# A change to a kernel

A Trainium2 kernel in Tile. Each change is traced through the code before it is run; then its result is given, and at the end why.

## The kernel

This version passes the check below.

~~~python
from contextlib import ExitStack
from itertools import chain
import concourse.bass as bass
import concourse.tile as tile
from concourse import mybir
from concourse.masks import make_identity
from concourse._compat import with_exitstack
F32 = mybir.dt.float32
BF16 = mybir.dt.bfloat16
F16 = mybir.dt.float16
F32R = mybir.dt.float32r
AF = mybir.ActivationFunctionType
ALU = mybir.AluOpType
AX = mybir.AxisListType
LN_EPS = 1e-5
ATT_EPS = 1e-6
MIN_SCALE = 1e-12
BLK = 16
ONE = 2.0**-14
TO_512 = 2.0**32
SHORT = 1.0 - 2.0**-13
STEP = 2.0**12
DOWN = 1.0 - 3 * 2.0**-24
@with_exitstack
def kernel_body(
    ctx: ExitStack,
    tc: tile.TileContext,
    x: bass.AP,
    wq: bass.AP,
    bq: bass.AP,
    wk: bass.AP,
    bk: bass.AP,
    wv: bass.AP,
    bv: bass.AP,
    gamma: bass.AP,
    w_gate: bass.AP,
    w_up: bass.AP,
    w_down: bass.AP,
    out: bass.AP,
):
    nc = tc.nc
    B, C, L = x.shape
    FF = w_gate.shape[0]
    P = 128
    T = 2
    GT = T * P
    NG = C // GT
    N = B * NG
    KC = L // P
    NB = FF // 64
    HF = T * FF
    NIC = HF // P
    CB = P // BLK
    NS = NIC + T * L // P
    I32 = mybir.dt.int32
    U16 = mybir.dt.uint16
    ctx.enter_context(tc.manual_schedule())
    const = ctx.enter_context(tc.tile_pool(name="const", bufs=1))
    small = ctx.enter_context(tc.tile_pool(name="small", bufs=3))
    tok = ctx.enter_context(tc.tile_pool(name="tok", bufs=1))
    alg = ctx.enter_context(tc.tile_pool(name="alg", bufs=1))
    ps_tp = ctx.enter_context(tc.tile_pool(name="ps_tp", bufs=2, space=bass.MemoryType.PSUM))
    ps_gu = ctx.enter_context(tc.tile_pool(name="ps_gu", bufs=3, space=bass.MemoryType.PSUM))
    ps_od = ctx.enter_context(tc.tile_pool(name="ps_od", bufs=1, space=bass.MemoryType.PSUM))
    dram = ctx.enter_context(tc.tile_pool(name="dram", bufs=2, space=bass.MemoryType.DRAM))
    ps_at = ctx.enter_context(tc.tile_pool(name="ps_at", bufs=1, space=bass.MemoryType.PSUM))
    ps_gr = ctx.enter_context(tc.tile_pool(name="ps_gr", bufs=1, space=bass.MemoryType.PSUM))
    def group_of(t: bass.AP, n: int) -> bass.AP:
        b, g = divmod(n, NG)
        return t[b, g * GT : (g + 1) * GT, :].rearrange("(p t) d -> p t d", t=T)
    x_sb = {}
    def load_x(n: int):
        if n < N:
            xt = tok.tile([P, T, L], F32, tag="x", name=f"x_{n}", bufs=5)
            nc.sync.dma_start(xt, group_of(x, n))
            x_sb[n] = xt
    x_last = {}
    def reload_x(n: int, tag: str = "xl"):
        if 0 <= n < N:
            x_last[n] = tok.tile([P, T, L], F32, tag=tag, name=f"xl_{n}", bufs=2)
            nc.sync.dma_start(x_last[n], group_of(x, n))
    chunks = [(j0, min(4, NB - j0)) for j0 in range(0, NB, 4)]
    wgu_n = []
    load_x(0)
    for j0, nb in chunks:
        tag, bufs = ("h", 3) if len(wgu_n) < 2 else ("hqt", 1)
        w = tok.tile([P, HF], F32, tag=tag, name=f"wgu_n{j0}", bufs=bufs)
        rows = slice(j0 * 64, (j0 + nb) * 64)
        for p0, part, queue in ((0, w_gate, nc.sync if j0 else nc.scalar), (64, w_up, nc.sync)):
            queue.dma_start(
                w[p0 : p0 + 64, 0 : nb * L].rearrange("p (j k) -> p j k", k=L),
                part[rows, :].rearrange("(j p) k -> p j k", p=64),
            )
        wgu_n.append(w)
        load_x(len(wgu_n))
    wqk_n = const.tile([P, 2, KC, L], F32, tag="wqk_n", name="wqk_n")
    nc.sync.dma_start(wqk_n[:, 0], wq.rearrange("(t p) k -> p t k", p=P))
    nc.sync.dma_start(wqk_n[:, 1], wk.rearrange("(t p) k -> p t k", p=P))
    wv_sb = const.tile([P, KC, L + 2], F32, tag="wv", name="wv_sb")
    for i in range(2):
        o = i * (P + 1)
        nc.sync.dma_start(
            wv_sb[:, :, o : o + P], wv[:, i * P : (i + 1) * P].rearrange("(t p) k -> p t k", p=P)
        )
    bqk_col = const.tile([P, 2 * KC], F32, tag="bqk", name="bqk_col")
    nc.sync.dma_start(bqk_col[:, 0:KC], bq.rearrange("(c p) -> p c", p=P))
    nc.sync.dma_start(bqk_col[:, KC:], bk.rearrange("(c p) -> p c", p=P))
    nc.sync.dma_start(wv_sb[:, :, P], bv.rearrange("(c p) -> p c", p=P))
    gam = const.tile([P, 1], F32, tag="gam", name="gam")
    nc.sync.dma_start(gam, gamma.partition_broadcast(P))
    load_x(4)
    wd_n = tok.tile([P, NS * P], F32, tag="se", name="wd_n", bufs=2)[:, 0:HF]
    nc.sync.dma_start(
        wd_n.rearrange("p (t i) -> p t i", t=KC), w_down.rearrange("(t p) i -> p t i", p=P)
    )
    load_x(5)
    load_x(6)
    ident = const.tile([P, P], F32, tag="ident", name="ident")
    make_identity(nc, ident)
    nc.gpsimd.memset(wv_sb[:, :, L + 1 : L + 2], 1.0)
    xns = []
    for i in range(4):
        xn = const.tile([P, T, L + 1], F32, tag=f"xn{i}", name=f"xn{i}")
        nc.gpsimd.memset(xn[:, :, L : L + 1], 1.0)
        xns.append(xn)
    nc.scalar.activation(small.tile([P, 1], F32, tag="warm", name="warm"), ident[:, 0:1], AF.Silu)
    def largest(sc: bass.AP, src: bass.AP):
        nc.vector.tensor_reduce(
            sc, src.rearrange("p a (n k) -> p a n k", k=BLK), AX.X, ALU.max, apply_absolute_value=True
        )
    def inverse(sc: bass.AP, nm: str, turned=None) -> bass.AP:
        n = sc.shape[1]
        tag = "invw" if turned is None else "inv"
        inv = small.tile([P, NS * CB], F32, tag=tag, name=f"inv_{nm}", bufs=2)[:, 0:n]
        nc.vector.tensor_scalar(sc, sc, 1.0 / 6.0, MIN_SCALE, ALU.mult, ALU.max)
        if turned is None:
            nc.vector.reciprocal(inv, sc)
        else:
            nc.vector.reciprocal(inv.rearrange("p (g b) -> p g b", b=CB), turned)
        return inv
    def over(y: bass.AP, src: bass.AP, inv: bass.AP):
        a, n = src.shape[1], inv.shape[1]
        nc.vector.scalar_tensor_tensor(
            y.rearrange("p (a n k) -> p a n k", a=a, k=BLK),
            src.rearrange("p a (n k) -> p a n k", k=BLK),
            DOWN,
            inv.rearrange("p (a n) -> p a n", a=a).unsqueeze(3).to_broadcast([P, a, n // a, BLK]),
            ALU.mult,
            ALU.mult,
        )
    def scaled(src: bass.AP, y: bass.AP, nm: str, multiplier=nc.vector):
        a = src.shape[1]
        n = y.shape[1] // BLK
        sc = small.tile([P, NIC * CB], F32, tag="sch", name=f"sc_{nm}")[:, 0:n]
        largest(sc, src)
        inv = inverse(sc, nm)
        if multiplier is nc.vector:
            over(y, src, inv)
        else:
            nc.vector.tensor_scalar(inv, inv, DOWN, None, ALU.mult)
            multiplier.tensor_tensor(
                y.rearrange("p (a n k) -> p a n k", a=a, k=BLK),
                src.rearrange("p a (n k) -> p a n k", k=BLK),
                inv.rearrange("p (a n) -> p a n", a=a).unsqueeze(3).to_broadcast([P, a, n // a, BLK]),
                ALU.mult,
            )
        return sc, y, nm
    def short(y: bass.AP, nm: str):
        return short_part(grid_tile(y, nm), y, 0, y.shape[1])
    def grid_tile(y: bass.AP, nm: str):
        if nm[0] in "gd":
            t = tok.tile([P, NS * P], F32, tag="y", name=f"t_{nm}", bufs=1).bitcast(F16)
        elif nm == "h1":
            t = tok.tile([P, NS * P], F32, tag="se", name=f"t_{nm}", bufs=2).bitcast(F16)
        else:
            t = tok.tile([P, NS * P], F16, tag="t", name=f"t_{nm}", bufs=1)
        return t[:, 0 : y.shape[1]]
    def short_part(t: bass.AP, y: bass.AP, lo: int, hi: int):
        upper = y.bitcast(BF16).rearrange("p (f two) -> p f two", two=2)[:, :, 1]
        nc.scalar.activation(t[:, lo:hi], upper[:, lo:hi], AF.Copy, scale=ONE * (1.0 + 2.0**-8))
        return t
    def on_grid(t: bass.AP, nm: str):
        q = t.bitcast(U16)
        nc.vector.tensor_scalar(q, q, TO_512, -TO_512, ALU.add, ALU.add)
        return t
    def rounded(state, t) -> bass.AP:
        sc, y, nm = state
        q = on_grid(t, nm)
        nc.vector.tensor_tensor(
            y.rearrange("p (n k) -> p n k", k=BLK),
            q.rearrange("p (n k) -> p n k", k=BLK),
            sc.unsqueeze(2).to_broadcast([P, sc.shape[1], BLK]),
            ALU.mult,
        )
        return y
    def inv_sqrt_first(v: bass.AP, nm: str):
        shape = list(v.shape)
        y = small.tile(shape, F32, tag=f"isq_y{shape}", name=f"isq_y_{nm}")
        r = small.tile(shape, F32, tag=f"isq_r{shape}", name=f"isq_r_{nm}")
        nc.vector.tensor_scalar(y.bitcast(I32), v.bitcast(I32), 1, None, ALU.logical_shift_right)
        nc.vector.tensor_scalar(
            y.bitcast(I32), y.bitcast(I32), -1.0, float(0x5F3759DF), ALU.mult, ALU.add
        )
        return y, r
    def inv_sqrt_steps(dst: bass.AP, v: bass.AP, y: bass.AP, r: bass.AP):
        for i in range(3):
            nc.gpsimd.tensor_tensor(r, y, y, ALU.mult)
            nc.gpsimd.tensor_tensor(r, r, v, ALU.mult)
            nc.gpsimd.tensor_scalar(r, r, -0.5, 1.5, ALU.mult, ALU.add)
            nc.gpsimd.tensor_tensor(y if i < 2 else dst, y, r, ALU.mult)
    def inv_sqrt(dst: bass.AP, v: bass.AP, nm: str):
        y, r = inv_sqrt_first(v, nm)
        for i in range(3):
            nc.vector.tensor_tensor(r, y, y, ALU.mult)
            nc.vector.scalar_tensor_tensor(r, r, -0.5, v, ALU.mult, ALU.mult)
            nc.vector.scalar_tensor_tensor(y if i < 2 else dst, r, 1.5, y, ALU.add, ALU.mult)
    stats, xnt, xqt, hs, gates = {}, {}, {}, {}, {}
    grams, whole, ready = {}, {}, {}
    def statistics(*ns: int):
        ns = [n for n in ns if n < N]
        if not ns:
            return
        K = T * len(ns)
        mv = small.tile([P, 3 * T, 2], F32, tag="mv", name=f"mv_{ns[0]}")[:, 0:K, :]
        st = small.tile([P, 3 * T, 6], F32, tag="bn", name=f"bn_{ns[0]}", bufs=2)[:, 0:K, :]
        for i, n in enumerate(ns):
            for t in range(T):
                nc.vector.bn_stats(st[:, i * T + t, :], x_sb[n][:, t, :])
        for i in range(K):
            nc.vector.bn_aggr(mv[:, i, :], st[:, i, :])
        ve = small.tile([P, 3 * T], F32, tag="ve", name=f"ve_{ns[0]}", bufs=2)[:, 0:K]
        nc.vector.tensor_scalar(ve, mv[:, :, 1], LN_EPS, None, ALU.add)
        return ns, mv, ve, inv_sqrt_first(ve, f"ln{ns[0]}")
    pair = {}
    def sums_of(n: int):
        if n >= N:
            return
        if n % 2:
            pair["ns"] = []
            for tag in ("total", "minus", "square"):
                pair[tag] = small.tile([P, 2 * T], F32, tag=tag, name=f"{tag}_{n}", bufs=2)
        i = len(pair["ns"]) * T
        pair["ns"].append(n)
        total, minus, square = (pair[tag][:, i : i + T] for tag in ("total", "minus", "square"))
        xn = xns[n % len(xns)]
        for t in range(T):
            nc.scalar.activation(xn[:, t, 0:L], x_sb[n][:, t, :], AF.Copy, accum_out=total[:, t : t + 1])
            yield
        nc.scalar.activation(minus, total, AF.Copy, scale=-1.0 / L)
        for t in range(T):
            nc.scalar.activation(
                xn[:, t, 0:L],
                x_sb[n][:, t, :],
                AF.Square,
                bias=minus[:, t : t + 1],
                accum_out=square[:, t : t + 1],
            )
            yield
    def deviation_steps():
        ns = pair["ns"]
        K = T * len(ns)
        minus, square = pair["minus"][:, 0:K], pair["square"][:, 0:K]
        v, y, r, rstd, shift = (
            small.tile([P, 2 * T], F32, tag=f"{tag}p", name=f"{tag}p_{ns[0]}")[:, 0:K]
            for tag in ("ve", "isq_y", "isq_r", "rstd", "shift")
        )
        nc.vector.tensor_scalar(v, square, 1.0 / L, LN_EPS, ALU.mult, ALU.add)
        yield
        nc.vector.tensor_scalar(y.bitcast(I32), v.bitcast(I32), 1, None, ALU.logical_shift_right)
        yield
        nc.vector.tensor_scalar(
            y.bitcast(I32), y.bitcast(I32), -1.0, float(0x5F3759DF), ALU.mult, ALU.add
        )
        yield
        for i in range(3):
            nc.vector.tensor_tensor(r, y, y, ALU.mult)
            yield
            nc.vector.scalar_tensor_tensor(r, r, -0.5, v, ALU.mult, ALU.mult)
            yield
            nc.vector.scalar_tensor_tensor(y if i < 2 else rstd, r, 1.5, y, ALU.add, ALU.mult)
            yield
        nc.vector.tensor_tensor(shift, minus, rstd, ALU.mult)
        for i, n in enumerate(ns):
            part = slice(i * T, (i + 1) * T)
            stats[n] = rstd[:, part], shift[:, part]
    def deviations(state):
        if state is None:
            return
        ns, mv, ve, first = state
        K = T * len(ns)
        rstd = small.tile([P, 3 * T], F32, tag="rstd", name=f"rstd_{ns[0]}")[:, 0:K]
        shift = small.tile([P, 3 * T], F32, tag="shift", name=f"shift_{ns[0]}")[:, 0:K]
        nc.gpsimd.tensor_scalar(shift, mv[:, :, 0], -1.0, None, ALU.mult)
        inv_sqrt_steps(rstd, ve, *first)
        nc.gpsimd.tensor_tensor(shift, shift, rstd, ALU.mult)
        for i, n in enumerate(ns):
            part = slice(i * T, (i + 1) * T)
            stats[n] = rstd[:, part], shift[:, part]
    def normalize(n: int):
        if n >= N:
            return
        rstd, shift = stats.pop(n)
        for t in range(T):
            nc.scalar.activation(
                xns[n % len(xns)][:, t, 0:L],
                x_sb[n][:, t, :],
                AF.Identity,
                scale=rstd[:, t : t + 1],
                bias=shift[:, t : t + 1],
            )
    def evict(dst: bass.AP, src: bass.AP):
        nc.scalar.copy(dst, src)
    def evict_over_one(dst: bass.AP, src: bass.AP):
        nc.scalar.activation(dst, src, AF.Copy, scale=1.0 / ONE)
    def gram_step(n: int):
        if n >= N:
            return
        b, g = divmod(n, NG)
        if g == 0:
            grams[b] = ps_gr.tile([P, 512], F32, tag="gram", name=f"gram_{b}")
        xn = xns[n % len(xns)]
        for t in range(T):
            for c, o in ((0, 0), (1, L + 1)):
                nc.tensor.matmul(
                    grams[b][:, o : o + L + 1 - c * P],
                    xn[:, t, c * P : (c + 1) * P],
                    xn[:, t, c * P : L + 1],
                    start=(g == 0 and t == 0 and c == 0),
                    stop=(g == NG - 1 and t == T - 1),
                    skip_group_check=True,
                )
    def turn_xn(n: int):
        if n >= N:
            return
        xn = xns[n % len(xns)]
        tp = ps_tp.tile([P, 512], F32, tag="tp", name=f"tp_xn{n}")
        for c in range(KC):
            for t in range(T):
                o = c * GT + t * P
                nc.tensor.transpose(tp[:, o : o + P], xn[:, t, c * P : (c + 1) * P], ident)
        xt = tok.tile([P, KC, GT], F32, tag="xnt", name=f"xnt_{n}", bufs=10)
        evict(xt.rearrange("p c t -> p (c t)"), tp)
        xnt[n] = xt
    def tokens(n: int) -> bass.AP:
        return xns[n % len(xns)][:, :, 0:L]
    def scale_x(n: int):
        y = tok.tile([P, T * L], F32, tag="f", name=f"y_x{n}", bufs=2)
        return scaled(tokens(n), y, f"x{n}")
    SPLIT = 5, 5, 6
    def turn_xq(n: int, xq: bass.AP):
        tp = ps_tp.tile([P, 512], F32, tag="tp", name=f"tp_xq{n}")
        for o in range(0, T * L, P):
            nc.tensor.transpose(tp[:, o : o + P], xq[:, o : o + P], ident)
        xq = tok.tile([P, T, KC, P], F32, tag=f"xq{n % 3}", name=f"xqt_{n}", bufs=2)
        evict_over_one(xq.rearrange("p t c k -> p (t c k)"), tp)
        xqt[n] = None, None, None, xq
    scales, there_sc, spread_sc, turned = {}, {}, {}, {}
    def scale_h(n: int, m: int = N):
        ng = NS if m < N else NIC
        scales[n] = small.tile([P, NS * CB], F32, tag="scs", name=f"scs_{n}", bufs=2)[:, 0 : ng * CB]
        sc = scales[n].rearrange("p (b g) -> p g b", b=CB)
        src = hs.pop(n).rearrange("p (t f) -> p t f", t=T)
        largest(sc[:, 0:NIC, :], src)
        if m < N:
            largest(sc[:, NIC:, :], tokens(m))
        inv = inverse(scales[n], f"h{n}", sc)
        y = tok.tile([P, NS * P], F32, tag="y", name=f"y_h{n}", bufs=1)[:, 0 : ng * P]
        over(y[:, 0:HF], src, inv[:, 0 : NIC * CB])
        if m < N:
            over(y[:, HF:], tokens(m), inv[:, NIC * CB :])
        return y
    def turn_scales(key):
        sc = scales.pop(key)
        n = sc.shape[1]
        tp = ps_tp.tile([P, 512], F32, tag="tp", name=f"tp_sc{key}")
        nc.tensor.transpose(tp[0:n, 0:P], sc, ident)
        st = small.tile([P, P], F32, tag="sct", name=f"sct_{key}", bufs=2)
        evict_over_one(st[0:n, :], tp[0:n, 0:P])
        there = dram.tile([NS * CB, P], F32, tag="there", name=f"there_{key}")
        nc.sync.dma_start(there[0:n, :], st[0:n, :])
        there_sc[key] = there, n
    def spread_scales(key, tag: str = "se"):
        there, n = there_sc.pop(key)
        most = NS * P if tag == "se" else HF
        se = tok.tile([P, most], F32, tag=tag, name=f"se_{key}", bufs=2 if tag == "se" else 3)[:, 0 : n * BLK]
        nc.sync.dma_start(
            se,
            there[0:n, :]
            .rearrange("(b g) t -> b (g t)", b=CB)
            .unsqueeze(1)
            .to_broadcast([CB, BLK, n * BLK]),
        )
        spread_sc[key] = se
    def turn_q(n: int, q: bass.AP, tag: str = "qt"):
        F = q.shape[1]
        most = NS if tag == "qt" else NIC
        qt = tok.tile([P, most, P], F16, tag=tag, name=f"qt_{n}", bufs=2 if tag == "qt" else 3)
        nc.sync.dma_start_transpose(qt[:, 0 : F // P, :], q)
        turned[n] = qt.rearrange("p g t -> p (g t)")
    def rescale_x(n: int, key: int):
        f = tok.tile([P, T * L], F32, tag="f", name=f"f_{n}", bufs=2)
        nc.gpsimd.tensor_tensor(f, turned[key][:, HF:], spread_sc[key][:, HF:], ALU.mult)
        return f
    def part(n: int, i: int):
        return tok.tile([P, T * L], F32R, tag=f"xq{i}", name=f"xq{i}_{n}", bufs=2)
    def part_a(n: int, f: bass.AP):
        a = part(n, 0)
        nc.scalar.activation(a, f, AF.Copy, scale=SHORT)
        xqt[n] = [a]
    def part_b(n: int, f: bass.AP):
        b = part(n, 1)
        nc.vector.tensor_tensor(b, f, xqt[n][0].bitcast(F32), ALU.subtract)
        xqt[n].append(b)
    def part_m(n: int, f: bass.AP):
        a, b = xqt[n]
        m = part(n, 2)
        nc.vector.scalar_tensor_tensor(m, b.bitcast(F32), -STEP, a.bitcast(F32), ALU.mult, ALU.add)
        xqt[n] = [z.rearrange("p (t c k) -> p t c k", t=T, c=KC) for z in (a, b, m, f)]
    def rescale_h(n: int, lo: int = 0, hi: int = HF, tag: str = "hqt"):
        if lo == 0:
            ht = tok.tile([P, HF], F32, tag=tag, name=f"hqt_{n}", bufs=1 if tag == "hqt" else 3)
            hqt[n] = ht.rearrange("p (g t) -> p g t", t=P)
        ht = hqt[n].rearrange("p g t -> p (g t)")
        nc.vector.tensor_tensor(ht[:, lo:hi], turned[n][:, lo:hi], spread_sc[n][:, lo:hi], ALU.mult)
        if hi == HF:
            turned.pop(n), spread_sc.pop(n)
    def gu_begin(n: int, t: int, i: int):
        j0, nb = chunks[i]
        if n not in hs:
            hs[n] = tok.tile([P, HF], F32, tag="h", name=f"h_{n}", bufs=3)
        gu = ps_gu.tile([P, 512], F32, tag="gu", name=f"gu_{n}_{t}_{i}")
        split = n >= SPLIT[i]
        if not split:
            pairs = [(xqt[n][3][:, t, c, :], wp[i, c][:, 0 : nb * P]) for c in range(KC)]
        else:
            cols = slice(j0 * P, (j0 + nb) * P)
            pairs = [(xqt[n][k][:, t, c, :], wgu[k][:, c, cols]) for k in range(2) for c in range(KC)]
        for k, (x_k, w_k) in enumerate(pairs):
            nc.tensor.matmul(
                gu[:, : nb * P], x_k, w_k, start=(k == 0), stop=(k == len(pairs) - 1), skip_group_check=True
            )
        if split:
            nc.scalar.activation(gu[:, : nb * P], gu[:, : nb * P], AF.Copy, scale=1.0 + 1.0 / STEP)
        return n, t, i, gu
    def gu_end(state, direct: bool = False):
        n, t, i, gu = state
        j0, nb = chunks[i]
        if n >= SPLIT[i]:
            cols = slice(j0 * P, (j0 + nb) * P)
            for c in range(KC):
                nc.tensor.matmul(
                    gu[:, : nb * P],
                    xqt[n][2][:, t, c, :],
                    wgu[2][:, c, cols],
                    start=False,
                    stop=(c == KC - 1),
                    skip_group_check=True,
                )
        pair = gu[:, : nb * P].rearrange("p (j s f) -> p j s f", s=2, f=64)
        si = tok.tile([P, 4, 64], F32, tag="si", name=f"si_{n}_{t}_{i}", bufs=3)
        nc.scalar.activation(si[:, :nb, :], pair[:, :, 0, :], AF.Silu)
        o = t * FF + j0 * 64
        h = hs[n][:, o : o + nb * 64].rearrange("p (j f) -> p j f", f=64)
        if direct:
            return h, si[:, :nb, :], pair[:, :, 1, :]
        up = tok.tile([P, 4, 64], F32, tag="up", name=f"up_{n}_{t}_{i}", bufs=3)
        nc.scalar.copy(up[:, :nb, :], pair[:, :, 1, :])
        nc.gpsimd.tensor_tensor(h, si[:, :nb, :], up[:, :nb, :], ALU.mult)
    def times_up(state):
        if state is not None:
            nc.vector.tensor_tensor(*state, ALU.mult)
    def gate_up(n: int, t: int, i: int):
        gu_end(gu_begin(n, t, i))
    hqt, ods = {}, {}
    def down(n: int, part: int, parts: int = 2, banks=None):
        half = NIC // T
        t, i = divmod(part, parts)
        if n not in ods:
            ods[n] = ps_od.tile([P, T, L], F32, tag="od", name=f"dn_{n}")
        size = (half + 1) // parts
        for i in range(i * size, (i + 1) * size):
            nc.tensor.matmul(
                ods[n][:, t, :],
                hqt[n][:, t * half + i, :],
                wdt[:, t * (half + 1) + i, :],
                start=(i == 0),
                stop=(i == half),
            )
    def gate_of(n: int):
        gates[n] = tok.tile([P, T, L], F32, tag="gate", name=f"gate_{n}", bufs=6)
        nc.scalar.activation(gates[n], ods.pop(n), AF.Silu)
        hqt.pop(n)
    zero = alg.tile([P, 512], BF16, tag="zero", name="zero")
    nc.gpsimd.memset(zero, 0.0)
    opened = {}
    def open_bank(pool, tag: str):
        od = pool.tile([P, 512], F32, tag=tag, name=f"zero_{tag}")
        nc.tensor.matmul(od, zero[:, 0:P], zero, start=True, stop=True)
        opened[tag] = od
    def keep_busy(count: int):
        for _ in range(count):
            nc.tensor.matmul(opened["at"], zero[:, 0:P], zero, start=True, stop=True)
    def preset(n: int, pool=ps_at, tag: str = "at"):
        m_b = whole[n // NG][1]
        ready[n] = pool.tile([P, T, L], F32, tag=tag, name=f"at_{n}")
        nc.scalar.copy(ready[n], m_b.unsqueeze(1).to_broadcast([P, T, L]))
    def attend(n: int, t: int):
        M = whole[n // NG][0]
        for c in range(KC):
            nc.tensor.matmul(
                ready[n][:, t, :],
                xnt[n][:, c, t * P : (t + 1) * P],
                M[:, c, :],
                start=False,
                stop=(c == KC - 1),
                skip_group_check=True,
            )
    def gated(n: int, od):
        nc.vector.tensor_tensor(gates[n], gates[n], od, ALU.mult)
    def finish(n: int, adder):
        if n < 0:
            return
        gate = gates.pop(n)
        adder.tensor_tensor(gate, gate, x_last.pop(n), ALU.add)
        to_store.append((n, gate))
    to_store = []
    def store():
        while to_store:
            n, gate = to_store.pop()
            nc.sync.dma_start(group_of(out, n), gate)
    def spread_rows(dst: bass.AP, t: bass.AP, nm: str):
        ps = ps_tp.tile([P, 512], F32, tag="tp", name=f"pb_{nm}")
        for c in range(KC):
            nc.tensor.transpose(
                ps[:, c * P : (c + 1) * P], t[:, c : c + 1].to_broadcast([P, P]), ident
            )
        evict(dst, ps[:, 0:L])
    def attention(b: int):
        gram = grams[b]
        S = alg.tile([P, KC, L + 1], F32, tag="S", name=f"S_{b}")
        evict(S[:, 0, :], gram[:, 0 : L + 1])
        evict(S[:, 1, P : L + 1], gram[:, L + 1 : L + 2 + P])
        yield
        ps = ps_tp.tile([P, 512], F32, tag="tp", name=f"pS_{b}")
        nc.tensor.transpose(ps[:, 0:P], S[:, 0, P:L], ident)
        evict(S[:, 1, 0:P], ps[:, 0:P])
        u_b = alg.tile([P, L], F32, tag="row", name=f"ub_{b}", bufs=2)
        spread_rows(u_b, S[:, :, L], f"u{b}")
        yield
        n2 = small.tile([P, 2 * KC], F32, tag="n2", name=f"n2_{b}", bufs=1)
        ru = small.tile([P, 2 * KC], F32, tag="ru", name=f"ru_{b}", bufs=1)
        Q = alg.tile([P, KC, L], F32, tag="Q", name=f"Q_{b}")
        yield
        xs = []
        for i, (pool, tag) in enumerate(
            ((ps_od, "od"), (ps_gu, "gu"), (ps_tp, "tp"), (ps_tp, "tp"))
        ):
            ps = pool.tile([P, 512], F32, tag=tag, name=f"px_{b}_{i}")
            for k in range(KC):
                nc.tensor.matmul(
                    ps[:, 0 : L + 1],
                    wqkt[:, k, i * P : (i + 1) * P],
                    S[:, k, :],
                    start=(k == 0),
                    stop=(k == KC - 1),
                )
            xs.append(ps)
        yield
        for i, ps in enumerate(xs):
            s, t = divmod(i, KC)
            prod = alg.tile([P, L], F32, tag="G1", name=f"prod_{b}_{i}")
            nc.vector.scalar_tensor_tensor(
                prod,
                ps[:, 0:L],
                1.0,
                wqk_n[:, s, t, :],
                ALU.mult,
                ALU.mult,
                accum_out=n2[:, i : i + 1],
            )
            nc.vector.tensor_copy(ru[:, i : i + 1], ps[:, L : L + 1])
            if s == 0:
                nc.vector.scalar_tensor_tensor(
                    Q[:, t, :], u_b, bqk_col[:, i : i + 1], ps[:, 0:L], ALU.mult, ALU.add
                )
        r = small.tile([P, 2 * KC], F32, tag="r", name=f"r_{b}", bufs=1)
        nc.vector.tensor_tensor(r, ru, nb_col, ALU.add)
        nc.vector.tensor_tensor(ru, ru, r, ALU.add)
        nc.vector.tensor_tensor(ru, ru, bqk_col, ALU.mult)
        nc.vector.tensor_tensor(n2, n2, ru, ALU.add)
        inv = small.tile([P, 2 * KC], F32, tag="invn", name=f"inv_{b}", bufs=1)
        yield
        inv_sqrt(inv, n2, f"n{b}")
        nc.vector.tensor_tensor(r, r, inv, ALU.mult)
        yield
        for t in range(KC):
            nc.vector.tensor_scalar(Q[:, t, :], Q[:, t, :], inv[:, t : t + 1], None, ALU.mult)
        yield
        yield
        yield
        ps = ps_tp.tile([P, KC, L], F32, tag="tp", name=f"pq_{b}")
        for k in range(KC):
            for t in range(KC):
                nc.tensor.transpose(
                    ps[:, k, t * P : (t + 1) * P], Q[:, t, k * P : (k + 1) * P], ident
                )
        R = alg.tile([P, KC, L], F32, tag="S", name=f"R_{b}")
        evict(R, ps)
        yield
        r_b = alg.tile([P, L], F32, tag="row", name=f"rb_{b}", bufs=2)
        spread_rows(r_b, r[:, 0:KC], f"r{b}")
        ps = ps_tp.tile([P, KC, L], F32, tag="tp", name=f"pa_{b}")
        for c in range(KC):
            j = slice(L + c * P, L + (c + 1) * P)
            for k in range(KC):
                nc.tensor.matmul(
                    ps[:, c, :], wqkt[:, k, j], R[:, k, :], start=(k == 0), stop=(k == KC - 1)
                )
        yield
        G1 = alg.tile([P, KC, L], F32, tag="G1", name=f"G1_{b}")
        for c in range(KC):
            i = KC + c
            nc.vector.scalar_tensor_tensor(
                G1[:, c, :], r_b, bqk_col[:, i : i + 1], ps[:, c, :], ALU.mult, ALU.add
            )
            nc.vector.tensor_scalar(
                G1[:, c, :], G1[:, c, :], inv[:, i : i + 1], 1.0, ALU.mult, ALU.add
            )
        yield
        pts = []
        for t in range(KC):
            ps = ps_tp.tile([P, 512], F32, tag="tp", name=f"pm_{b}_{t}")
            for k in range(KC):
                nc.tensor.matmul(
                    ps[:, 0 : L + 2],
                    G1[:, k, t * P : (t + 1) * P],
                    wv_sb[:, k, :],
                    start=(k == 0),
                    stop=(k == KC - 1),
                )
            pts.append(ps)
        tg = small.tile([P, KC], F32, tag="tg", name=f"tg_{b}", bufs=1)
        for t, ps in enumerate(pts):
            nc.vector.scalar_tensor_tensor(
                tg[:, t : t + 1], r[:, t : t + 1], ATT_EPS, ps[:, L + 1 : L + 2], ALU.mult, ALU.add
            )
        nc.vector.reciprocal(tg, tg)
        nc.vector.tensor_scalar(tg, tg, gam, None, ALU.mult)
        MT = alg.tile([P, KC, L + 1], F32, tag="Q", name=f"MT_{b}")
        for t, ps in enumerate(pts):
            d = slice(t * (P + 1), t * (P + 1) + P)
            rest = slice(0, P + 1) if t else slice(P, L + 1)
            nc.vector.scalar_tensor_tensor(
                MT[:, t, d], ps[:, d], tg[:, t : t + 1], ident, ALU.mult, ALU.add
            )
            nc.vector.tensor_scalar(MT[:, t, rest], ps[:, rest], tg[:, t : t + 1], None, ALU.mult)
        yield
        yield
        ps = ps_tp.tile([P, KC, L], F32, tag="tp", name=f"pM_{b}")
        for k in range(KC):
            o = k * (P + 1)
            for t in range(KC):
                nc.tensor.transpose(ps[:, k, t * P : (t + 1) * P], MT[:, t, o : o + P], ident)
        M = alg.tile([P, KC, L], F32, tag="M", name=f"M_{b}", bufs=1)
        evict(M, ps)
        m_b = alg.tile([P, L], F32, tag="mrow", name=f"mb_{b}", bufs=1)
        spread_rows(m_b, MT[:, :, P], f"m{b}")
        whole[b] = M, m_b
    wgu = [const.tile([P, KC, NB * P], F32R, tag=f"wgu{i}", name=f"wgu{i}") for i in range(3)]
    wp = {}
    def scale_gu(i: int, multiplier):
        y = wgu_n[i][:, 0 : chunks[i][1] * L]
        return scaled(y.unsqueeze(1), y, f"gu{i}", multiplier)
    def turn_gu(i: int, wz):
        j0, nb = chunks[i]
        for c in range(KC):
            tp = ps_tp.tile([P, 512], F32, tag="tp", name=f"tp_gu{j0}_{c}")
            for j in range(nb):
                nc.tensor.transpose(
                    tp[:, j * P : (j + 1) * P], wz[:, j * L + c * P : j * L + (c + 1) * P], ident
                )
            wp[i, c] = tok.tile([P, 512], F32, tag="gate", name=f"wp_{i}_{c}", bufs=6)
            evict_over_one(wp[i, c][:, : nb * P], tp[:, : nb * P])
    def split_gu(i: int):
        j0, nb = chunks[i]
        cols = slice(j0 * P, (j0 + nb) * P)
        rest = [
            alg.tile([P, 512], F32, tag=tag, name=f"rest_{i}_{tag}", bufs=1)[:, 0 : nb * P] for tag in ("M", "G1")
        ]
        c_, d_, m_ = ([w[:, c, cols] for c in range(KC)] for w in wgu)
        for c in range(KC):
            nc.scalar.activation(c_[c], wp[i, c][:, 0 : nb * P], AF.Copy, scale=SHORT)
            nc.gpsimd.tensor_tensor(rest[c], wp[i, c][:, 0 : nb * P], c_[c].bitcast(F32), ALU.subtract)
        yield
        for c in range(KC):
            nc.scalar.activation(d_[c], rest[c], AF.Copy, scale=STEP)
            nc.gpsimd.tensor_tensor(rest[c], d_[c].bitcast(F32), c_[c].bitcast(F32), ALU.subtract)
        yield
        for c in range(KC):
            nc.scalar.activation(m_[c], rest[c], AF.Copy, scale=1.0 / STEP)
        yield
    wdt = const.tile([P, NIC + 1, L], F32, tag="wdt", name="wdt")
    def turn_d(wdz):
        half = NIC // T
        H = P // 2
        ends = small.tile([P, KC, P], F32, tag="ends", name="ends", bufs=1)
        w3 = wdz.rearrange("p (t f) -> p t f", t=KC)
        nc.scalar.copy(ends[:, :, 0:H], w3[:, :, FF - H : FF])
        nc.scalar.copy(ends[:, :, H:P], w3[:, :, 0:H])
        nc.gpsimd.memset(wdt[H:P, half, :], 0.0)
        nc.gpsimd.memset(wdt[0:H, half + 1, :], 0.0)
        for i in range(0, NIC - 1, 2):
            tp = ps_tp.tile([P, 512], F32, tag="tp", name=f"tp_d{i}")
            at = [i + k if i + k < half else i + k + 2 for k in range(2)]
            for k in range(2):
                f0 = at[k] * P if at[k] < half else (at[k] - half - 2) * P + H
                for t in range(KC):
                    nc.tensor.transpose(
                        tp[:, k * L + t * P : k * L + (t + 1) * P], w3[:, t, f0 : f0 + P], ident
                    )
            if at[1] == at[0] + 1:
                evict_over_one(wdt[:, at[0] : at[0] + 2, :].rearrange("p i n -> p (i n)"), tp)
            else:
                for k in range(2):
                    evict_over_one(wdt[:, at[k], :], tp[:, k * L : (k + 1) * L])
            yield
        tp = ps_tp.tile([P, 512], F32, tag="tp", name="tp_d")
        for t in range(KC):
            nc.tensor.transpose(tp[:, t * P : (t + 1) * P], ends[:, t, :], ident)
        evict_over_one(wdt[0:H, half, :], tp[0:H, 0:L])
        evict_over_one(wdt[H:P, half + 1, :], tp[H:P, 0:L])
        yield
    wqkt = const.tile([P, KC, 2 * L], F32, tag="wqkt", name="wqkt")
    def turn_qk():
        for c in range(KC):
            tp = ps_tp.tile([P, 512], F32, tag="tp", name=f"tp_qk{c}")
            for s in range(2):
                for t in range(KC):
                    o = s * L + t * P
                    nc.tensor.transpose(
                        tp[:, o : o + P], wqk_n[:, s, t, c * P : (c + 1) * P], ident
                    )
            evict(wqkt[:, c, :], tp)
    nb_col = const.tile([P, 2 * KC], F32, tag="nb", name="nb_col")
    def spread_biases():
        nc.gpsimd.tensor_scalar(nb_col, bqk_col, float(C), None, ALU.mult)
    def short_of(state):
        return short(state[1], state[2])
    def pieces(n: int, i: int):
        for t in range(T):
            gate_up(n, t, i)
    open_bank(ps_at, "at")
    deviations(statistics(0))
    w0 = scale_gu(0, nc.vector)
    normalize(0)
    tw = short_of(w0)
    moments = statistics(1)
    s_x = scale_x(0)
    deviations(moments)
    tx = short_of(s_x)
    gram_step(0)
    turn_xn(0)
    keep_busy(9)
    wz = rounded(w0, tw)
    normalize(1)
    xz = rounded(s_x, tx)
    turn_gu(0, wz)
    turn_xq(0, xz)
    w1 = scale_gu(1, nc.gpsimd)
    s_x = scale_x(1)
    moments = statistics(2)
    gate_up(0, 0, 0)
    tx = short_of(s_x)
    tw = short_of(w1)
    gate_up(0, 1, 0)
    deviations(moments)
    gram_step(1)
    turn_xn(1)
    keep_busy(5)
    turn_xq(1, rounded(s_x, tx))
    w2 = scale_gu(2, nc.gpsimd)
    pieces(1, 0)
    wz = rounded(w1, tw)
    normalize(2)
    tw = short_of(w2)
    turn_gu(1, wz)
    moments = statistics(3)
    s_x = scale_x(2)
    deviations(moments)
    tx = short_of(s_x)
    gram_step(2)
    turn_xn(2)
    pieces(0, 1)
    wz = rounded(w2, tw)
    normalize(3)
    pieces(1, 1)
    turn_xq(2, rounded(s_x, tx))
    s_x = scale_x(3)
    tx = short_of(s_x)
    moments = statistics(4, 5, 6)
    pieces(2, 0)
    gram_step(3)
    turn_xn(3)
    xz = rounded(s_x, tx)
    deviations(moments)
    turn_gu(2, wz)
    wd = scaled(wd_n.unsqueeze(1), wd_n, "d")
    pieces(2, 1)
    normalize(4)
    pieces(0, 2)
    td = short_of(wd)
    turn_xq(3, xz)
    s_x = scale_x(4)
    tx = short_of(s_x)
    pieces(1, 2)
    wdz = rounded(wd, td)
    turn_qk()
    wd_turns = turn_d(wdz)
    parts = split_gu(0)
    next(parts)
    pieces(2, 2)
    next(parts)
    load_x(7)
    load_x(8)
    load_x(9)
    y_h = scale_h(0)
    normalize(5)
    gate_up(3, 0, 0)
    next(wd_turns)
    next(wd_turns)
    gate_up(3, 1, 0)
    th = short(y_h, "h0")
    next(wd_turns)
    next(wd_turns)
    gram_step(4)
    turn_xn(4)
    for _ in wd_turns:
        pass
    turn_scales(0)
    spread_scales(0)
    turn_xq(4, rounded(s_x, tx))
    turn_q(0, on_grid(th, "h0"))
    next(parts)
    gate_up(3, 0, 1)
    gate_up(3, 1, 1)
    y_h = scale_h(1, 5)
    normalize(6)
    th = short(y_h, "h1")
    deviations(statistics(7, 8))
    spread_biases()
    gate_up(3, 0, 2)
    gate_up(3, 1, 2)
    gram_step(5)
    turn_xn(5)
    turn_scales(1)
    rescale_h(0)
    spread_scales(1)
    turn_q(1, on_grid(th, "h1"))
    def downs(n: int):
        for q in range(2 * T):
            down(n, q)
        gate_of(n)
    def attends(*ns: int):
        for i in ns:
            for t in range(T):
                attend(i, t)
    def close(f: int):
        gated(f, ready.pop(f))
        finish(f, nc.gpsimd)
    att = None
    def turn():
        if att:
            next(att, None)
    DIRECT = 0, 1, 2, 3
    late = []
    small_ones = iter(())
    def little(count: int = 1):
        for _ in range(count):
            next(small_ones, None)
    for s in range(3, N - 1):
        load_x(s + 7)
        reload_x(s - 7)
        f = s - 7
        more_x = s + 3 < N
        parts_x = 4 < s + 2 < N
        pairs = [(s + 1, t, i) for i in range(len(chunks)) for t in range(T)]
        for _ in parts:
            pass
        if s < 2 + len(chunks):
            parts = split_gu(s - 2)
            next(parts)
        turn()
        u0 = gu_begin(*pairs[0])
        if s % 2 and s > 3 and s + 4 < N:
            small_ones = deviation_steps()
        sums = sums_of(s + 6)
        for h in late:
            times_up(h)
        if parts_x:
            xs = rescale_x(s + 2, s - 2)
        y_h = scale_h(s - 1, s + 3)
        little(3)
        th = grid_tile(y_h, f"h{s - 1}")
        def shorts():
            short_part(th, y_h, 0, FF)
            short_part(th, y_h, FF, HF)
            if more_x:
                short_part(th, y_h, HF, NS * P)
        gram_step(s + 3)
        if more_x and (s + 3) % NG == NG - 1:
            att = attention((s + 3) // NG)
        turn()
        if s > 3:
            down(s - 3, 0)
        u1 = gu_begin(*pairs[1])
        next(sums, None)
        h0 = gu_end(u0, s > 3 and 0 in DIRECT)
        next(sums, None)
        if s > 3:
            shorts()
        times_up(h0)
        if s > 3:
            down(s - 3, 1)
        if f > 0:
            close(f - 1)
        if s > 3:
            turn_scales(s - 1)
            spread_scales(s - 1)
        u2 = gu_begin(*pairs[2])
        if s == 3:
            h1 = gu_end(u1)
            shorts()
        little(3)
        if s > 3:
            h1 = gu_end(u1, 1 in DIRECT)
        if parts_x and s > 3:
            part_a(s + 2, xs)
        times_up(h1)
        little(2)
        turn()
        down(s - 3, 0 if s == 3 else 2)
        down(s - 3, 1 if s == 3 else 3)
        q = on_grid(th, f"h{s - 1}")
        little(20)
        turn_q(s - 1, q)
        if f >= 0:
            preset(f)
        u3 = gu_begin(*pairs[3])
        if s == 3:
            down(0, 2)
            down(0, 3)
            turn_scales(2)
            spread_scales(2)
        gate_of(s - 3)
        h2 = gu_end(u2, s > 3 and 2 in DIRECT)
        times_up(h2)
        if parts_x and s > 3:
            part_b(s + 2, xs)
            part_m(s + 2, xs)
        u4 = gu_begin(*pairs[4])
        h3 = gu_end(u3, s > 3 and 3 in DIRECT)
        if parts_x and s == 3:
            part_a(s + 2, xs)
        times_up(h3)
        rescale_h(s - 2)
        if parts_x and s == 3:
            part_b(s + 2, xs)
            part_m(s + 2, xs)
        if f >= 0:
            attend(f, 0)
        next(parts, None)
        u5 = gu_begin(*pairs[5])
        h4 = gu_end(u4, s > 3 and 4 in DIRECT)
        normalize(s + 4)
        next(sums, None)
        next(sums, None)
        if f >= 0:
            attend(f, 1)
        h5 = gu_end(u5, s > 3 and 5 in DIRECT)
        late = h4, h5
        turn()
        turn_xn(s + 3)
        store()
        turn()
    n = N - 1
    f = n - 7
    banks = (ps_at, "at"), (ps_gr, "gram"), (ps_gu, "gu"), (ps_gu, "gu"), (ps_gu, "gu")
    for h in late:
        times_up(h)
    turn()
    for bank in banks[1:]:
        open_bank(*bank)
    close(f - 1)
    store()
    reload_x(f)
    reload_x(f + 1)
    reload_x(f + 2, "f")
    for i in range(f + 3, N):
        x_last[i] = x_sb[i]
    y_h = scale_h(n - 1)
    for i in range(5):
        preset(f + i, *banks[i])
    th = short(y_h, f"h{n - 1}")
    downs(n - 3)
    turn_scales(n - 1)
    attends(f)
    rescale_h(n - 2, tag="h")
    spread_scales(n - 1)
    turn_q(n - 1, on_grid(th, f"h{n - 1}"))
    downs(n - 2)
    y_h = scale_h(n)
    th = short(y_h, f"h{n}")
    close(f)
    store()
    attends(f + 1, f + 2)
    turn_scales(n)
    spread_scales(n, "h")
    turn_q(n, on_grid(th, f"h{n}"))
    attends(f + 3, f + 4)
    preset(f + 5, *banks[0])
    rescale_h(n - 1)
    close(f + 1)
    close(f + 2)
    close(f + 3)
    store()
    preset(f + 6, *banks[1])
    preset(f + 7, *banks[2])
    attends(f + 5)
    downs(n - 1)
    close(f + 4)
    store()
    attends(f + 6, f + 7)
    rescale_h(n, 0, (NIC // T + 1) * P, tag="h")
    rescale_h(n, (NIC // T + 1) * P)
    close(f + 5)
    close(f + 6)
    store()
    gate = tok.tile([P, T, L], F32, tag="gate", name=f"gate_{n}", bufs=6)
    for t in range(T):
        for q in range(2):
            down(n, t * 2 + q)
        nc.scalar.activation(gate[:, t, :], ods[n][:, t, :], AF.Silu)
        nc.vector.tensor_tensor(gate[:, t, :], gate[:, t, :], ready[n][:, t, :], ALU.mult)
        nc.vector.tensor_tensor(gate[:, t, :], gate[:, t, :], x_last[n][:, t, :], ALU.add)
        nc.sync.dma_start(group_of(out, n)[:, t, :], gate[:, t, :])
_INS = [
    'L0_attn_x',
    'L0_attn_Wq',
    'L0_attn_bq',
    'L0_attn_Wk',
    'L0_attn_bk',
    'L0_attn_Wv',
    'L0_attn_bv',
    'L0_attn_gamma',
    'L0_ffn_w_gate',
    'L0_ffn_w_up',
    'L0_ffn_w_down',
]
_OUTS = [((4, 2048, 256), 'float32')]
def kernel(**inputs):
    import numpy as _np
    import concourse.bacc as _bacc
    import concourse.tile as _tile
    from concourse import mybir as _mybir
    from concourse.bass_utils import run_bass_kernel_spmd as _run
    nc = _bacc.Bacc("TRN2", target_bir_lowering=False, num_devices=1)
    arrays, args = {}, []
    for name in _INS:
        a = _np.ascontiguousarray(inputs[name])
        arrays[f"in_{name}_dram"] = a
        args.append(nc.dram_tensor(f"in_{name}_dram", a.shape, _mybir.dt.from_np(a.dtype), kind="ExternalInput").ap())
    for i, (shape, dtype) in enumerate(_OUTS):
        dt = _mybir.dt.from_np(_np.dtype(dtype))
        args.append(nc.dram_tensor(f"out_{i}_dram", shape, dt, kind="ExternalOutput").ap())
    with _tile.TileContext(nc) as tc:
        kernel_body(tc, *args)
    r = _run(nc, [arrays], core_ids=[0])
    got = tuple(r.results[0][f"out_{i}_dram"] for i in range(len(_OUTS)))
    return got[0]
~~~

## The check

Each version is built for the chip and then run in the instruction-level simulator with its race detector on. The run must end, and the outputs must be finite and agree with the reference within bounds. A version can fail by a data race, a semaphore race, a deadlock, NaN or inf, wrong values, a read of memory that it has not written, or a refusal by the build. The simulator fills memory that was never written with NaN and refuses most reads of bytes that still belong to an earlier tile. Tile gives a tile its slot at its first write; tiles of one tag take their slots in the order in which the code first writes them, while other ready work may be reordered; a deadlock over slots is found when the kernel is built.

## Change 1, to the kernel above

~~~diff
--- before.py
+++ after.py
@@ -117,6 +117,8 @@
     load_x(6)
     ident = const.tile([P, P], F32, tag="ident", name="ident")
     make_identity(nc, ident)
+    ident16 = const.tile([P, P], BF16, tag="ident16", name="ident16")
+    nc.scalar.copy(ident16, ident)
     nc.gpsimd.memset(wv_sb[:, :, L + 1 : L + 2], 1.0)
     xns = []
     for i in range(4):
@@ -391,15 +393,15 @@
             .to_broadcast([CB, BLK, n * BLK]),
         )
         spread_sc[key] = se
-    def turn_q(n: int, q: bass.AP, tag: str = "qt"):
-        F = q.shape[1]
-        most = NS if tag == "qt" else NIC
-        qt = tok.tile([P, most, P], F16, tag=tag, name=f"qt_{n}", bufs=2 if tag == "qt" else 3)
-        nc.sync.dma_start_transpose(qt[:, 0 : F // P, :], q)
-        turned[n] = qt.rearrange("p g t -> p (g t)")
+    def turn_chunks(q: bass.AP, g0: int, g1: int, nm: str) -> bass.AP:
+        tp = ps_tp.tile([P, 1024], BF16, tag="tp", name=f"tp_q{nm}_{g0}")
+        for g in range(g0, g1):
+            o = (g - g0) * P
+            nc.tensor.transpose(tp[:, o : o + P], q[:, g * P : (g + 1) * P].bitcast(BF16), ident16)
+        return tp[:, 0 : (g1 - g0) * P].bitcast(F16)
     def rescale_x(n: int, key: int):
         f = tok.tile([P, T * L], F32, tag="f", name=f"f_{n}", bufs=2)
-        nc.gpsimd.tensor_tensor(f, turned[key][:, HF:], spread_sc[key][:, HF:], ALU.mult)
+        nc.vector.tensor_tensor(f, turn_chunks(turned[key], NIC, NS, f"x{n}"), spread_sc[key][:, HF:], ALU.mult)
         return f
     def part(n: int, i: int):
         return tok.tile([P, T * L], F32R, tag=f"xq{i}", name=f"xq{i}_{n}", bufs=2)
@@ -416,14 +418,16 @@
         m = part(n, 2)
         nc.vector.scalar_tensor_tensor(m, b.bitcast(F32), -STEP, a.bitcast(F32), ALU.mult, ALU.add)
         xqt[n] = [z.rearrange("p (t c k) -> p t c k", t=T, c=KC) for z in (a, b, m, f)]
-    def rescale_h(n: int, lo: int = 0, hi: int = HF, tag: str = "hqt"):
-        if lo == 0:
-            ht = tok.tile([P, HF], F32, tag=tag, name=f"hqt_{n}", bufs=1 if tag == "hqt" else 3)
-            hqt[n] = ht.rearrange("p (g t) -> p g t", t=P)
-        ht = hqt[n].rearrange("p g t -> p (g t)")
-        nc.vector.tensor_tensor(ht[:, lo:hi], turned[n][:, lo:hi], spread_sc[n][:, lo:hi], ALU.mult)
-        if hi == HF:
-            turned.pop(n), spread_sc.pop(n)
+    def rescale_h(n: int, tag: str = "hqt"):
+        ht = tok.tile([P, HF], F32, tag=tag, name=f"hqt_{n}", bufs=1 if tag == "hqt" else 3)
+        hqt[n] = ht.rearrange("p (g t) -> p g t", t=P)
+        q = turned.pop(n)
+        for g0, g1 in ((0, 8), (8, NIC)):
+            cols = slice(g0 * P, g1 * P)
+            nc.vector.tensor_tensor(
+                ht[:, cols], turn_chunks(q, g0, g1, f"h{n}"), spread_sc[n][:, cols], ALU.mult
+            )
+        spread_sc.pop(n)
     def gu_begin(n: int, t: int, i: int):
         j0, nb = chunks[i]
         if n not in hs:
@@ -839,7 +843,7 @@
     turn_scales(0)
     spread_scales(0)
     turn_xq(4, rounded(s_x, tx))
-    turn_q(0, on_grid(th, "h0"))
+    turned[0] = on_grid(th, "h0")
     next(parts)
     gate_up(3, 0, 1)
     gate_up(3, 1, 1)
@@ -855,7 +859,7 @@
     turn_scales(1)
     rescale_h(0)
     spread_scales(1)
-    turn_q(1, on_grid(th, "h1"))
+    turned[1] = on_grid(th, "h1")
     def downs(n: int):
         for q in range(2 * T):
             down(n, q)
@@ -896,7 +900,7 @@
         sums = sums_of(s + 6)
         for h in late:
             times_up(h)
-        if parts_x:
+        if parts_x and s > 3:
             xs = rescale_x(s + 2, s - 2)
         y_h = scale_h(s - 1, s + 3)
         little(3)
@@ -942,7 +946,7 @@
         down(s - 3, 1 if s == 3 else 3)
         q = on_grid(th, f"h{s - 1}")
         little(20)
-        turn_q(s - 1, q)
+        turned[s - 1] = q
         if f >= 0:
             preset(f)
         u3 = gu_begin(*pairs[3])
@@ -960,6 +964,7 @@
         u4 = gu_begin(*pairs[4])
         h3 = gu_end(u3, s > 3 and 3 in DIRECT)
         if parts_x and s == 3:
+            xs = rescale_x(s + 2, s - 2)
             part_a(s + 2, xs)
         times_up(h3)
         rescale_h(s - 2)
@@ -1006,7 +1011,7 @@
     attends(f)
     rescale_h(n - 2, tag="h")
     spread_scales(n - 1)
-    turn_q(n - 1, on_grid(th, f"h{n - 1}"))
+    turned[n - 1] = on_grid(th, f"h{n - 1}")
     downs(n - 2)
     y_h = scale_h(n)
     th = short(y_h, f"h{n}")
@@ -1015,7 +1020,7 @@
     attends(f + 1, f + 2)
     turn_scales(n)
     spread_scales(n, "h")
-    turn_q(n, on_grid(th, f"h{n}"))
+    turned[n] = on_grid(th, f"h{n}")
     attends(f + 3, f + 4)
     preset(f + 5, *banks[0])
     rescale_h(n - 1)
@@ -1030,8 +1035,7 @@
     close(f + 4)
     store()
     attends(f + 6, f + 7)
-    rescale_h(n, 0, (NIC // T + 1) * P, tag="h")
-    rescale_h(n, (NIC // T + 1) * P)
+    rescale_h(n, tag="h")
     close(f + 5)
     close(f + 6)
     store()
~~~

### Trace

1. The hunks, in order.
 - Setup: adds `ident16`, a BF16 [128,128] const tile written by `nc.scalar.copy(ident16, ident)`.
 - `turn_q` (DMA transpose into a separate `qt` tile) becomes `turn_chunks`: PE transposes of `q` into a `ps_tp` tile, tag "tp", [128,1024] BF16.
 - `rescale_x`: moves from gpsimd to vector and reads PSUM from `turn_chunks`.
 - `rescale_h`: loses `lo`/`hi` and works in two chunks, (0,8) and (8,NIC).
 - Prologue: `turned[0]` and `turned[1]` now hold the `on_grid` result itself.
 - Loop: `rescale_x` runs early only for s > 3; `turned[s - 1] = q`; for s == 3 `rescale_x` sits before `part_a`.
 - Tail: `turned[n - 1]` and `turned[n]` hold `q`; the split `rescale_h(n)` becomes one call.

2. Sizes. The chunks (0,4), (4,4), (8,3) used by the code (three `SPLIT` entries, six `pairs`) and an odd half of NIC with `size = (half + 1) // parts` fit NB = 11: FF = 704, HF = 1408, NIC = 11, NS = 15, CB = 8. `NS * CB` = 120 rows fit 128 partitions. A chunk of 8 blocks is 1024 BF16 = 2048 bytes, exactly one bank. The others have 3 and 4 blocks. The PSUM pools stay at 2+3+1+1+1 = 8 banks. SBUF gains 256 bytes for `ident16` and loses the `qt` tiles, so space closes.

3. Operands. `nc.tensor.transpose(tp[...], q[...].bitcast(BF16), ident16)`: input, identity and output are all BF16. The Trainium skill's PSUM page says a transpose writes the input dtype uncast, and that 2-byte elements land correctly where pairs are aligned words with unit step and even run. Offsets here are multiples of 256 bytes with 128-element runs, so that holds. The same page says a transpose clears the bank's bits; nothing accumulates in a "tp" tile across these writes. The vector multiply takes one PSUM input and one SBUF input, which is within the limit of one PSUM tensor input.

4. Do F16 bits read as BF16 make a NaN? `ONE` = 2^-14 is 0x0400 in F16, and the grid multiples reach only a few units. The exponent field read as BF16 is far from all ones, and nonzero grid values are at 0x0400 and above, outside the BF16 subnormals (below 0x0080). Values close.

5. Who writes `ident16`? `make_identity(nc, ident)` precedes the scalar copy, and the first reader is `rescale_h(0)`, much later. Tile orders both. Closed.

6. Lifetime of `q`. Earlier the DMA transpose was the last reader of the grid tile. Now `turn_chunks` reads it at `rescale_x` and `rescale_h`. The tile comes from `grid_tile`: h0 from tag "t" (bufs=1), h1 from tag "se" (bufs=2), h2 onwards from tag "t", bufs=1.

7. Prologue. t_h0 is read by `rescale_h(0)` before the loop. Tag "se": wd_n in slot A, se_0 in B, t_h1 in A (after `turn_d` has consumed wd_n), se_1 in B (after `rescale_h(0)`, which is coded before `spread_scales(1)`). No cycle.

8. s = 3. `shorts()` writes t_h2 into the only "t" slot; t_h0's last read, `rescale_h(0)`, is already behind. Then `spread_scales(2)` wants se_2 in slot A, held by t_h1. Its readers are `rescale_x(5, 1)` and `rescale_h(1)`, both later in the code. Does this lock? The waiting instruction is a DMA on the sync queue. What the readers need on that queue, se_1, was issued before it. hqt_1 needs hqt_0 free, and `down(0, ...)` stands before. Nothing between waits on se_2, as `rescale_h(2)` belongs to s = 4. That closes: the sync queue stalls and is released by the PE transposes.

9. s = 4. `turned[2]` is the t_h2 tile. `rescale_x(6, 2)` transposes its blocks 11..14 first. Then `th = grid_tile(y_h, "h3")` names a new tile of tag "t", and `shorts()` on scalar is its first write. Slot "t" has `bufs=1`, so this write waits for every reader of t_h2. The remaining readers are the PE transposes in `rescale_h(s - 2)` = `rescale_h(2)`, coded after `u4` and `h3`.

10. Can PE reach those transposes while scalar waits at `shorts()`? The body runs under `tc.manual_schedule()`. Queue order on PE before them: `down(1, 0)`, `u1`, `gu_end(u0)`, `down(1, 1)`, `turn_scales(3)`, `u2`, `gu_end(u1)`, `down(1, 2)`, `down(1, 3)`, `u3`, `gu_end(u2)`, `u4`, `gu_end(u3)`. For chunk 0, s+1 = 5 ≥ 5, so `gu_begin` splits and adds a scalar `activation` on its bank. The activation of `u2` (chunk 1, SPLIT 5) is coded after `shorts()` on scalar. `gu_end(u2)`'s matmuls with `start=False` must follow that activation. Also tag "gu" has three slots: u0, u1, u2, with u3 reusing u0 and u4 reusing u1, and u1's reader `AF.Silu` in `gu_end(u1, ...)` stands after `shorts()` on scalar.

11. The cycle: scalar `short_part(th, ...)` of h3 waits for PE transposes of t_h2; these stand behind `gu_end(u2)` and `u4` on PE; those wait for scalar instructions behind `short_part`. The skill makes ScalarE strict FIFO and matmuls start in program order, so neither queue passes the other. Vector has a second loop: `q = on_grid(th, ...)` needs `shorts()` and stands before the multiplies of `rescale_h(2)`; its two chunks plus earlier "tp" tiles share two slots.

12. Could reordering save it? Without engine order, t_h3 only needs the `rescale_h(2)` transposes, which do not depend on t_h3. But `tc.manual_schedule()` marks the written order as the one kept; how far the builder would move work is not printed. On the written order the cycle is certain, and it repeats at each later s.

13. Tail. `short(y_h, h{n-1})` is written before `rescale_h(n - 2, tag="h")`, again with t_h{n-2} live in the one slot. PE stands at `downs(n - 3)`, `turn_scales(n - 1)` and `attends(f)` first; the "sct" evict and `preset` involve scalar. `short(y_h, h{n})` likewise precedes `rescale_h(n - 1)`, with `turn_scales(n)` and `preset(f + 5)` between. The same hazard repeats, after the first one.

14. Weighing. Shapes, dtypes, banks and values close. The lifetime of the grid tile does not: one "t" slot must hold t_h2 until late in s = 4, while t_h3 is first written earlier on an engine that PE's path to the last t_h2 read depends on. Tile guards the slot by waiting, so neither stale data nor a race arises. The forecast is a slot deadlock, found at build.

Verdict before the run: it deadlocks (chance of passing: 4 in 100).

### Result

The version deadlocked.

~~~text
DeadlockException: Deadlock detected!
Tile t_h3_1101 (needed by I-1125, InstActivation from kernel.py::182) is waiting for a slot of tag 't' of pool 'tok' (bufs=1); all of that tag's slots are held by t_h2_941.
Tile pb_u0_1157 (needed by I-1158, InstMatmult from kernel.py::538) is waiting for a slot of tag 'tp' of pool 'ps_tp' (bufs=2); all of that tag's slots are held by pS_0_1153, tp_sc3_1132.
If the tiles on a line above must be live at the same time, raise bufs= for their tag or give some of them another tag.
  line 1079, in kernel: with _tile.TileContext(nc) as tc:
~~~

## Trying a fix

Steps 9 to 11 found it: t_h3_1101, wanted by I-1125, waits on t_h2_941 in the one slot of tag 't'. The 'tp' line with tp_sc3_1132 likely follows from the blocked scalar queue. Two grid tiles are live, so tag 't' needs bufs=2, which also covers the tail.

~~~diff
--- before.py
+++ after.py
@@ -176,5 +176,5 @@
             t = tok.tile([P, NS * P], F32, tag="se", name=f"t_{nm}", bufs=2).bitcast(F16)
         else:
-            t = tok.tile([P, NS * P], F16, tag="t", name=f"t_{nm}", bufs=1)
+            t = tok.tile([P, NS * P], F16, tag="t", name=f"t_{nm}", bufs=2)
         return t[:, 0 : y.shape[1]]
     def short_part(t: bass.AP, y: bass.AP, lo: int, hi: int):
~~~

With two slots t_h3 is written beside t_h2, and t_h4 finds t_h2 already read by rescale_h(2); the tail also holds two at most. The new slot takes 3840 bytes per partition, less than the 7680 freed with qt. The two 'tp' slots drain in written order once scalar moves. The remaining risk is a hidden fault in the BF16 transposes of F16 bits or in se_2 waiting for t_h1 in iteration s = 3. Chance of passing: 85 in 100.

The patched version passed the check.

The run confirms that with two slots for tag "t" neither the loop nor the tail deadlocks. The failing build gave no message about the tail, so the run does not show that the tail alone would have locked. It did not run on a chip. The patch cures the fault for the check and adds no ordering. It gives up 3840 bytes per partition and no part of the change. The two named risks, the BF16 transposes and se_2 at s = 3, did not appear.

## Why change 1 failed

A tile's first write waits for a slot until the last use of the tile that holds it. When more spans overlap in the code than the tag has slots, this deadlocks only if that last use waits in turn on the new tile's first write. `se_2` at s = 3 waits for t_h1 without such a cycle and passes. Before the change the transposing DMA in `turn_q` was the grid tile's last reader, issued before the next `shorts()`. Now `rescale_h(2)` reads t_h2 after the `shorts()` that first writes t_h3. PE stops inside `attention(0)`: the tiles in both "tp" slots are evicted by scalar instructions coded behind `short_part`.

On a chip. The build stops while the instructions are being ordered, so no program exists and nothing reaches a chip.

The trace in hindsight. The forecast was right. Steps 9 and 11 decided it. Step 10 is false in its list, "Queue order on PE before them: `down(1, 0)`, `u1`": it leaves out `u0`, the transposes of `rescale_x(6, 2)`, `gram_step(7)` and the pieces of `attention(0)`. The first PE stop is pb_u0, before `down(1, 2)`, not `gu_end(u2)`. Step 4 is false: "nonzero grid values are at 0x0400 and above"; adding 2^32 rounds to multiples of 512, so 0x0200 occurs, still above 0x0080. Step 2's NB = 11 is inferred, as the weight shapes are not printed. Step 12 left the ordering open; the result settles it. Step 13 treats its two places alike, which is too strong. With one slot and the written order, PE and vector can finish `rescale_h(n - 2, tag="h")` through the one "tp" slot that `turn_scales(n - 1)` leaves free, so `short(y_h, h{n-1})` only waits. At `rescale_h(n - 1)` the second chunk needs the first chunk's multiply, which stands on vector behind `on_grid(th, f"h{n}")`, and there the cycle closes. The tail was not reached in the failing build; the patched version has two slots there and passed.

To carry over. When a DMA copy is replaced by a later direct read of its source tile, recount that tile's `bufs` over its longer life, and walk each engine's written order, generator pieces such as `attention` included, from the next first write to the old last read.
